# A change to a kernel

A Trainium2 kernel in raw Bass. Each change is traced through the code before it is run; then its result is given, and at the end why.

## The inputs

From the reference program:

~~~python
kernel_name = 'mk_decoder_preln_d2_seqx_r8_778fd9'
~~~

The reference program's inputs, by name, type and shape:

~~~text
x: float32 [128, 64, 128]
ctx_1024: float32 [128, 64, 128]
mask_Bx1xS2_bk0: bool [128, 1, 64]
L0_attn_wq: float32 [128, 128]
L0_attn_bq: float32 [128]
L0_attn_wk: float32 [64, 128]
L0_attn_bk: float32 [64]
L0_attn_wv: float32 [64, 128]
L0_attn_bv: float32 [64]
L0_attn_wo: float32 [128, 128]
L0_attn_bo: float32 [128]
L0_attn_ln_g: float32 [128]
L0_attn_ln_b: float32 [128]
L0_xattn_Wq: float32 [128, 128]
L0_xattn_bq: float32 [128]
L0_xattn_Wk: float32 [128, 128]
L0_xattn_bk: float32 [128]
L0_xattn_Wv: float32 [128, 128]
L0_xattn_bv: float32 [128]
L0_xattn_We: float32 [128, 256]
L0_xattn_be: float32 [128]
L0_ffn_gamma: float32 [128]
L0_ffn_beta: float32 [128]
L0_ffn_w_q: float32 [2048, 128]
L0_ffn_keys: float32 [8, 32, 2, 128]
L0_ffn_key_in: float32 [1024, 128]
L0_ffn_key_out: float32 [1024, 128]
L1_attn_q_w: float32 [128, 128]
L1_attn_q_b: float32 [128]
L1_attn_k_w: float32 [128, 128]
L1_attn_k_b: float32 [128]
L1_attn_v_w: float32 [128, 128]
L1_attn_v_b: float32 [128]
L1_attn_o_w: float32 [128, 128]
L1_attn_o_b: float32 [128]
L1_xattn_W_out: float32 [128, 128]
L1_xattn_scale: float32 []
L1_xattn_log_C: float32 []
L1_ffn_router_w: float32 [128, 8]
L1_ffn_up_w: float32 [8, 128, 512]
L1_ffn_down_w: float32 [8, 512, 128]
~~~

## The kernel

This version passes the check below. Parts that the changes do not touch are left out, as marked.

~~~python
from contextlib import ExitStack
import numpy as np
import concourse.bass as bass
from concourse import mybir
P = 128
SEQ = 64
HEADS = 16
DH = P // HEADS
PAIRS = HEADS // 2
SETS = 2
PER_SET = HEADS // SETS
PARTS = 3
# ... lines 13 to 16 left out
NKEY = 32
BLOCK = 32
PH = 8
TOPK = 8
NEXP = NKEY * NKEY
CHUNKS = NEXP // P
# ... lines 23 to 47 left out
        self.t, self.u, self.pair = t, u, pair
    def now(self, base=0):
        return self.t + (base + 1)
    def before(self, n, base=0):
        return self.t + (base + 1 - n)
# ... lines 53 to 58 left out
def need(eng, sem, value):
    if isinstance(value, int) and value <= 0:
        return
    eng.wait_ge(sem, value)
def tile_col(block, T):
    return block.rearrange("p (t o) -> p t o", o=1)[:, T.t, :]
def staggered(nc, eng, tiles, segments, unrolled=0):
    lag = max(l for l, _ in segments)
    peel = max(lag + 2 + lag % 2, unrolled)
    for s in range(peel):
        for l, seg in segments:
            if s >= l:
                seg(Tile(s - l, (s - l) % 2, (s - l) // 2))
    with nc.Fori(peel // 2, tiles // 2, engines=[eng.engine]) as i:
        for u in range(2):
            for l, seg in segments:
                seg(Tile(2 * i + (u - l), (u - l) % 2, i + (u - l) // 2))
    for s in range(tiles, tiles + lag):
        for l, seg in segments:
            if s - l < tiles:
                seg(Tile(s - l, (s - l) % 2, (s - l) // 2))
def build(nc, x, ctxT, ctx, mask, consts, rows, cols, wq0, wk0, wv0, wo0, xWq, xWk, xWvT, xWeT, wqk, keysT, key_inT,
          key_out, wq1, wk1, wv1, wo1, wout, scal, router, up, down, out):
    NT = x.shape[0] // P
    NG = NT // GROUP
    with ExitStack() as es:
        def sb(name, shape, dt=F32):
            return es.enter_context(nc.sbuf_tensor(name, shape, dt))
        def sem(name):
            return es.enter_context(nc.semaphore(name))
# ... lines 89 to 99 left out
        Mk = sb("Mk", [P, 2 * PH * NKEY])
# ... lines 101 to 128 left out
        ident = C("ident")
        WORK = 19200
        work_space = ExitStack()
        w8 = work_space.enter_context(nc.sbuf_tensor("w8", [P, 2 * NEXP], F32))
# ... lines 133 to 139 left out
        kin = w8[:, 0:NEXP]
        kout = w8[:, 1024:2048].rearrange("p (c d) -> p c d", c=CHUNKS)
        top = [0]
        def carve(n):
            a = top[0]
            top[0] += n
            assert top[0] <= WORK, top[0]
            return work[:, a:a + n]
# ... lines 148 to 170 left out
        rqk = carve(2 * PH * P).rearrange("p (n d) -> p n d", n=2 * PH)
        rkey = carve(2 * PH * NKEY).rearrange("p (n d) -> p n d", n=2 * PH)
# ... lines 173 to 192 left out
        NS = PH * NKEY
        BEST = 2 * PH * TOPK
# ... lines 195 to 198 left out
        DIFF = carve(2 * (BEST + 2 * NS)).rearrange("p (u n) -> p u n", u=2)
        EX = carve(2 * (BEST + 5 * NS)).rearrange("p (u n) -> p u n", u=2)
        V8 = carve(2 * BEST).rearrange("p (u n k) -> p u n k", u=2, k=TOPK)
        CD = carve(PH * PAIRED).rearrange("p (h n) -> p h n", h=PH)
        T8 = carve(2 * PH * TOPK).rearrange("p (u h k) -> p u h k", u=2, k=TOPK)
# ... lines 204 to 218 stand in the diff
        def keys_diff(u):
            return DIFF[:, u, BEST:].rearrange("p (s h k) -> p s h k", s=2, h=PH)
        def keys_of(u):
            return EX[:, u, BEST:BEST + 2 * NS].rearrange("p (s h k) -> p s h k", s=2, h=PH)
        def best_of(u):
            return EX[:, u, 0:BEST].rearrange("p (s h k) -> p s h k", s=2, h=PH)
        def terms_of(u):
            return EX[:, u, BEST + NS:BEST + 5 * NS].rearrange("p (n h k) -> p n h k", n=4, h=PH)
        WIDE_Y, REST, DEEP_X = 1, 2, 3
        FAR = 2.0 ** 100
        NEXT_BELOW = 1.0 - 2.0 ** -24
        chosen_terms = XY[:, 2:6].rearrange("p n h k -> p (n h) k")
# ... lines 231 to 237 stand in the diff
        RING = 2
        SLOTS = 4
        STEPS = 2 * MOE
        AHEAD = 4
# ... lines 242 to 260 left out
        h_up = sb("h_up", [P, RING, 2, WIDE], F32R)
        w_low, d_low = sb("w_low", [P, MOE, HID], F32R), sb("d_low", [P, MOE, HC, P], F32R)
        h_low = sb("h_low", [P, RING, 2, WIDE], F32R)
        assert RING * 2 * WIDE == after_aTg
        sb("routing_work", [P, lg_end - after_aTg])
        a_up, a_low = sb("a_up", [P, 2, WIDE], F32R), sb("a_low", [P, 2, WIDE], F32R)
        gT = sb("gates_turned", [P, 2, WIDE])
        prod, acc, GB = sb("weighted", [P, WIDE]), sb("summed", [P, 2, WIDE]), sb("gates_spread", [P, SLOTS, WIDE])
        assert lg_end + (7 + SLOTS) * WIDE >= attn_end
        w_up, d_up = sb("w_up", [P, MOE, HID], F32R), sb("d_up", [P, MOE, HC, P], F32R)
        assert lg_end + 4 * WIDE + 2 * MOE * HID + (5 + SLOTS) * WIDE <= WORK
        gate_rows = nc.dram_tensor("gate_rows", [NT // QUAD, MOE, WIDE], F32).ap()
        ps = es.enter_context(nc.psum_tensor("ps", [P, 8, 512], F32))
        def bank(b, a, n=P):
            return ps[:, b, a:a + n]
        psS = ps[:, 0:2, :].rearrange("p b (n k) -> p (b n) k", k=SEQ)
        psPT = ps[:, 2:4, :]
        psST = ps[:, 0:2, :]
# ... lines 279 to 285 left out
        psOh = ps[:, 7, 0:PAIRS * 2 * (DH + 1)].rearrange("p (i b d) -> p i b d", i=PAIRS, b=2)
        def group_bank(b, n=P):
            return ps[:, b, 0:GROUP * n].rearrange("p (t d) -> p t d", t=GROUP)
        psE, psVT, psSx, psVx, psAx, psXT, psXO = (group_bank(0), group_bank(1), group_bank(2, SEQ), group_bank(3), group_bank(4),
                                                   group_bank(5), group_bank(6))
        psAg, psYg = [group_bank(4), group_bank(5)], [group_bank(6), group_bank(7)]
        psRg = [group_bank(6, MOE), group_bank(7, MOE)]
        psBN = group_bank(7)
        psTurn, psRoute = group_bank(6), group_bank(6, MOE)
# ... lines 295 to 301 stand in the diff
        psD = [bank(4 + n, 0, WIDE) for n in range(2)]
        gates_of = t64[:, 0:8, :].rearrange("p n t -> p (n t)")[:, 0:2 * QUAD * MOE].rearrange("p (u t n) -> p u t n", u=2, t=QUAD)
        psGT = ps[0:MOE, 7, 0:WIDE]
        psB = bank(7, 0, WIDE).rearrange("p (t d) -> p t d", t=QUAD)
        cTv = cT[:, :].rearrange("p (t b q) -> p t b q", b=2, q=SEQ)
        cTt = cT[:, :].rearrange("p (t d) -> p t d", d=P)
        xTt = xT_all.rearrange("p (t d) -> p t d", d=P)
        cT_quad = cT[:, :].rearrange("p (t d) -> p t d", d=WIDE)
        xs_quad = xs[:, :, :].rearrange("p (s t) d -> p s t d", t=QUAD)
        xs_g, o_g, xT_g, cT_g = by_group(xs), by_group(o_all), by_group(xTt), by_group(cTt)
# ... lines 312 to 322 left out
        phase = sem("phase_ready")
# ... lines 324 to 347 left out
        cand_ready, cand_seen, far_ready, rest_ready, terms_ready = (
            sem("candidates_ready"), sem("candidates_seen"), sem("far_ready"), sem("rest_ready"), sem("terms_ready"))
        rank_seen, keys_turned = sem("rank_seen"), sem("keys_turned")
        less_second, in2_ready, top_ready, hot_ready = (
            sem("less_second"), sem("in_top2_ready"), sem("top_ready"), sem("one_hot_ready"))
# ... lines 353 to 360 stand in the diff
        up_done, hid_ready, h_up_ready, h_split, down_done = (
            sem("up_done"), sem("hidden_ready"), sem("hidden_up_ready"), sem("hidden_split"), sem("down_done"))
        gb_in = [sem(f"gates_spread{n}_in") for n in range(SLOTS)]
        prod_ready, acc_done, back_done, out_ready = sem("prod_ready"), sem("acc_done"), sem("back_done"), sem("out_ready")
        PHASE = dict(attn0=1, norm0=2, out0=3, cross0=4, memory=5, attn1=6, cross1=7, routing=8, experts=9)
# ... lines 366 to 374 left out
        def _(sp):
# ... lines 376 to 390 left out
            for n in range(X_PARTS):
                part = slice(n * NT // X_PARTS, (n + 1) * NT // X_PARTS)
                sp.dma_start(xs[:, part, :], xv[:, part, :]).then_inc(x_in[n], 16)
            for dst, src in loads:
                sp.dma_start(dst, src).then_inc(loaded, 16)
            sp.dma_start(cT[:, :], ctxT).then_inc(ctx_loaded, 16)
            sp.wait_ge(phase, PHASE["norm0"])
            sp.dma_start(kin, key_inT).then_inc(tables, 16)
# ... lines 399 to 404 stand in the diff
            sp.wait_ge(phase, PHASE["cross1"])
            ctx_v, ctxT_v = ctx.rearrange("(t p) d -> t p d", p=P), ctxT.rearrange("p (t c) -> t p c", c=P)
            def ctx_load(T):
                need(sp, vb_ready, T.before(2, ATTN["cross1"]))
                sp.dma_start(ctile[:, T.u, :], ctx_v[T.t]).then_inc(ctx_in[T.u], 16)
            def keys_load(T):
                need(sp, sT_done, T.before(2))
                sp.dma_start(ctx_keys[:, T.u, :], ctxT_v[T.t]).then_inc(keys_in[T.u], 16)
            staggered(nc, sp, NT, [(0, ctx_load), (0, keys_load)])
            ov = out.rearrange("(t p) d -> p t d", p=P)
            def keep_gate_rows(T):
                sp.wait_ge(gT_ready, T.now())
                sp.dma_start(gate_rows[T.t], gT[0:MOE, T.u, :]).then_inc(rows_out, 16)
            def spread_gates(T):
                sp.wait_ge(rows_out, T.step(16, 16))
                for e in range(MOE):
                    need(sp, prod_ready, T.step(MOE, e + 1 - SLOTS))
                    sp.dma_start(GB[:, e % SLOTS, :], gate_rows[T.t, e].unsqueeze(0).to_broadcast([P, WIDE])).then_inc(gb_in[e % SLOTS], 16)
            def store(T):
                sp.wait_ge(out_ready, T.now())
                sp.dma_start(ov.rearrange("p (s t) d -> p s t d", t=QUAD)[:, T.t], xs_quad[:, T.t]).then_inc(stored, 16)
            staggered(nc, sp, NT // QUAD, [(0, keep_gate_rows), (0, spread_gates), (2, store)])
            sp.wait_ge(stored, 16 * (NT // QUAD))
        @block.gpsimd
        def _(pool):
# ... lines 430 to 437 left out
            pool.tensor_tensor(part_rows, ident[:, 0:PARTS], ident[:, SEQ:SEQ + PARTS], ALU.add)
            pool.tensor_copy(bias_parts[:, 0], R("bv0")).then_inc(bias_step, 1)
            pool.wait_ge(bias_step, 1)
            pool.tensor_tensor(bias_rest[:, 0], R("bv0"), bias_parts[:, 0], ALU.subtract).then_inc(bias_step, 1)
# ... lines 442 to 444 left out
            pool.tensor_tensor(bias_rest[:, 1], bias_rest[:, 0], bias_parts[:, 1], ALU.subtract).then_inc(bias_step, 1)
# ... lines 446 to 451 left out
            pool.tensor_tensor(bias_rest[:, 0], bias_rest[:, 0], bias_rest[:, 2], ALU.add).then_inc(bias_step, 1)
            pool.wait_ge(bias_step, 6)
            pool.tensor_tensor(bias_b[:, :], bias_b[:, :], bias_rest[:, 0], ALU.add).then_inc(bias_ready, 1)
# ... lines 455 to 464 left out
            def add_output_bias(T):
                pool.wait_ge(xn_ready, T.now(NORM["attn0"]))
                pool.tensor_tensor(xs[:, T.t, :], xs[:, T.t, :], R("bo0"), ALU.add).then_inc(x_biased, 1)
            pool.wait_ge(phase, PHASE["attn0"])
            staggered(nc, pool, NT, [(0, spread(ATTN["attn0"])), (0, add_output_bias)])
# ... lines 470 to 472 left out
            def moments(T):
# ... lines 474 to 481 left out
                pool.tensor_tensor(total, st[:, :, 1], st[:, :, 4], ALU.add)
                pool.tensor_tensor(apart, st[:, :, 1], st[:, :, 4], ALU.subtract)
                pool.tensor_tensor(square, st[:, :, 2], st[:, :, 5], ALU.add).then_inc(moment_step, 1)
# ... lines 485 to 487 left out
                pool.tensor_scalar(square, square, 1.0 / P, EPS, ALU.mult, ALU.add).then_inc(moment_step, 1)
# ... lines 489 to 491 left out
                pool.tensor_tensor(square, square, apart, ALU.add).then_inc(moment_step, 1)
# ... lines 493 to 499 left out
            staggered(nc, pool, NG, [(0, moments)])
            pool.wait_ge(phase, PHASE["memory"])
            def candidates(T):
# ... lines 503 to 506 left out
                pool.tensor_tensor(CD[:, :, 0:TOP2 * TOPK].rearrange("p h (i j) -> p h i j", i=TOP2),
                                   x[:, :, 0:TOP2].unsqueeze(3).to_broadcast([P, PH, TOP2, TOPK]),
                                   y.unsqueeze(2).to_broadcast([P, PH, TOP2, TOPK]), ALU.mult)
                pool.tensor_tensor(CD[:, :, TOP2 * TOPK:].rearrange("p h (i j) -> p h i j", i=DEEP),
                                   x[:, :, TOP2:].unsqueeze(3).to_broadcast([P, PH, DEEP, TOP2]),
                                   y[:, :, 0:TOP2].unsqueeze(2).to_broadcast([P, PH, DEEP, TOP2]), ALU.mult).then_inc(cand_ready, 1)
            def terms(T):
                u = T.u
# ... lines 515 to 530 stand in the diff
                pool.tensor_tensor(deep, rest, second[:, 1], ALU.mult).then_inc(terms_ready, 1)
# ... lines 532 to 539 stand in the diff
            def ctx_values(T):
                u = T.u
                pool.wait_ge(ctx_in[u], T.pair * 16 + 16)
                need(pool, pv_done, T.before(2, ATTN["cross1"]))
                need(pool, w_split, T.before(LATER + 1))
# ... lines 545 to 557 left out
            def lower_weights(T):
# ... lines 559 to 562 left out
                pool.tensor_tensor(w_low_parts[:, T.t], up_parts[:, T.t], w_up_parts[:, T.t], ALU.subtract)
                pool.tensor_tensor(d_low_parts[:, T.t], down_parts[:, T.t], d_up_parts[:, T.t], ALU.subtract).then_inc(w_split, 1)
            staggered(nc, pool, NT, [(0, ctx_values), (LATER, lower_weights)])
        @block.scalar
        def _(act):
            act.wait_ge(loaded, 16 * N_LOADS)
            act.activation(sc[:, 2:3], sc[:, 1:2], ACT.Exp).then_inc(bound_ready, 1)
            act.activation(maskq_b[:, :], C("mask_q"), ACT.Copy)
            act.activation(maskk_b[:, :, :].rearrange("p g c -> p (g c)"), C("mask_k"), ACT.Copy).then_inc(masks_ready, 1)
            act.wait_ge(folds_done, 1)
            act.activation(small[:, A1, :], bank(0, 0), ACT.Copy)
            act.activation(small[:, A2, :], bank(0, P), ACT.Copy)
            act.activation(sc[:, 30:31], bank(5, 0, 1), ACT.Copy)
            act.activation(Mk[:, :], ps[:, 1, :], ACT.Copy).then_inc(folds_ready, 1)
# ... lines 577 to 579 left out
            def copy_aT(base, projected, projected_base):
                def seg(T):
                    act.wait_ge(aT_raw, T.now(base))
                    need(act, projected, T.before(2, projected_base))
                    act.activation(aT[:, T.u, :], psA, ACT.Copy).then_inc(aT_ready, 1)
# ... lines 585 to 590 left out
            def copy_probsT(base, half):
                def seg(T):
# ... lines 593 to 595 left out
                    act.activation(PT[:, T.u, half * 512:half * 512 + 512], psPT[:, half, :], ACT.Copy).then_inc(turned_ready, 1)
# ... lines 597 to 611 left out
            def copy_v(base):
                def seg(T):
                    act.wait_ge(v_done, T.now(base))
                    need(act, pv_done, T.before(2, base))
                    for h in range(2):
                        part = slice(SEQ * h, SEQ * h + SEQ)
                        ins = act.activation(VBp[part, T.u, :, :, h, 0:DH], psV[part, :].rearrange("p (b i d) -> p b i d", b=2, i=PAIRS), ACT.Copy)
# ... lines 619 to 628 left out
            def copy_oT(base):
                def seg(T):
                    act.wait_ge(oT_done, T.now(base))
                    need(act, y_done, T.before(2, PROJ["cross1"]))
                    act.activation(OT[:, T.u, :], psOT, ACT.Copy).then_inc(oT_ready, 1)
# ... lines 634 to 636 left out
            act.wait_ge(phase, PHASE["attn0"])
            b0 = ATTN["attn0"]
            staggered(nc, act, NT, [(6, copy_probsT(b0, 1)), (5, exps(b0)), (2, copy_aT(NORM["attn0"], v_done, b0)), (0, scaled_rows),
# ... lines 640 to 647 left out
            staggered(nc, act, NG, [(0, squares)])
# ... lines 649 to 653 left out
            staggered(nc, act, NG, [(1, copy_ints)])
            deviations(5)
            act.wait_ge(phase, PHASE["cross0"])
            def copy_xnT(T):
                act.wait_ge(aT_raw, T.now(NORM["cross0"]))
                need(act, e_done, T.before(2))
                act.activation(aTg[:, T.u], psAx, ACT.Copy).then_inc(aT_ready, 1)
# ... lines 661 to 668 left out
            def x_exps(T):
# ... lines 670 to 672 left out
                act.activation(Vt[:, u], psVx, ACT.Copy).then_inc(v_ready, 1)
# ... lines 674 to 680 left out
            def copy_pT(T):
                act.wait_ge(pT_raw, T.now())
                need(act, xo_done, T.before(2))
                act.activation(PBT[:, T.u], psXT, ACT.Copy).then_inc(pT_ready, 1)
# ... lines 685 to 691 left out
            def keep_xT(T):
                act.wait_ge(bn_raw, T.now())
                act.activation(xT_g[:, T.t], psBN, ACT.Copy).then_inc(bn_ready, 1)
            staggered(nc, act, NG, [(1, copy_xnT), (3, copy_pT), (2, x_exps), (1, entangle), (6, keep_xT), (5, normed_rows)])
# ... lines 696 to 698 left out
            act.activation(KI.rearrange("p (j i) -> p i j", j=NKEY), kin.rearrange("p (i j) -> p i j", j=NKEY), ACT.Copy).then_inc(keys_turned, 1)
            deviations(6, 1)
            act.wait_ge(phase, PHASE["memory"])
            def normed(T):
                need(act, sim_done, T.before(2))
                act.activation(xb[:, T.u, :], xTt[:, T.t, :], ACT.Identity, scale=sc[:, 13:14], bias=sc[:, 14:15])\
                    .then_inc(xb_ready, 1)
            def key_exps(T):
# ... lines 707 to 709 left out
                act.activation(EX[:, T.u, 0:BEST + 2 * NS], DIFF[:, T.u], ACT.Exp).then_inc(ex_ready, 1)
            def exps_before_gelu(T):
                if T.u == 1:
                    key_exps(T)
            def exps_after_gelu(T):
                if T.u == 0:
                    key_exps(T)
            def best_one_hot(T):
                act.wait_ge(d_ready, T.now())
                need(act, scaled_ready, T.before(2))
                act.activation(hots[:, :, T.u], keys_diff(T.u), ACT.Relu, scale=FAR, bias=1.0).then_inc(top_ready, 1)
            def scaled_one_hots(T):
                u = T.u
                act.wait_ge(hot_ready, T.now())
                act.wait_ge(rz_ready, T.now())
                need(act, sides_ready, T.before(1))
                for h in range(PH):
                    ins = act.activation(one_hot_sides[:, :, :, h, :], one_hots_of(u)[:, :, :, h, :], ACT.Copy, scale=RZ[:, u, h:h + 1])
                ins.then_inc(scaled_ready, 1)
            def above_floor(T):
                u = T.u
                act.wait_ge(floor_ready, T.now())
                act.wait_ge(terms_ready, T.now())
                need(act, xy_ready, T.before(1))
                for h in range(PH):
# ... lines 735 to 744 stand in the diff
            b1 = ATTN["attn1"]
            staggered(nc, act, NT, [(3, copy_probsT(b1, 1)), (0, copy_aT(NORM["attn1"], v_done, b1)), (5, turned_output), (2, exps(b1)),
                                    (0, copy_k("attn1")), (0, copy_q("attn1")), (1, copy_v(b1)), (2, copy_probsT(b1, 0))])
            deviations(8)
            act.wait_ge(experts_in, 32)
            for e in range(0, MOE, 2):
                act.activation(w_up[:, e:e + 2].rearrange("p e h -> p (e h)"), up_w[:, e:e + 2].rearrange("p e h -> p (e h)"), ACT.Copy)
            for e in range(0, MOE, 2):
                ins = act.activation(d_up[:, e:e + 2].rearrange("p e c d -> p (e c d)"),
                                     down_w[:, e:e + 2].rearrange("p e c d -> p (e c d)"), ACT.Copy)
            ins.then_inc(w_step, 1)
            act.wait_ge(phase, PHASE["cross1"])
# ... lines 757 to 765 left out
            staggered(nc, act, NT, [(2, tanhs), (4, copy_oT(OUTT["cross1"])), (2, bounded_exps)])
            deviations(9)
            act.wait_ge(phase, PHASE["routing"])
            def keep_aT(g, bank):
                act.wait_ge(aT_raw, NORM["routing"] + g + 1)
                act.activation(cT_g[:, g], bank, ACT.Copy).then_inc(aT_ready, 1)
# ... lines 772 to 782 left out
            def upper_half(T, k):
# ... lines 784 to 786 left out
                act.activation(h_up[:, n], hid[n], ACT.Copy).then_inc(h_up_ready, 1)
# ... lines 788 to 798 left out
            staggered(nc, act, NT // QUAD, [(0, of(gelu, 0)), (0, of(upper_half, 0)), (0, between)], unrolled=BESIDE + 1)
        @block.tensor
        def _(pe):
# ... lines 802 to 806 left out
            for n in range(2 * PH):
# ... lines 808 to 812 left out
            def transposed(base, banks):
                def seg(T):
                    pe.wait_ge(xn_ready, T.now(base))
                    need(pe, aT_ready, T.before(len(banks), base))
                    for t in range(GROUP):
                        ins = pe.transpose(banks[T.u % len(banks)][:, t, :], xng[:, T.u, t, :], ident)
                    ins.then_inc(aT_raw, 1)
                return seg
            def transposed_beside_q(name, nbase):
                base = ATTN[name]
                def seg(T):
# ... lines 824 to 827 left out
                    pe.transpose(psA, xn[:, T.u, :], ident).then_inc(aT_raw, 1)
# ... lines 829 to 884 left out
            def scoresT(base):
                def seg(T):
                    u = T.u
                    pe.wait_ge(keys_in[u], T.pair * 16 + 16)
# ... lines 889 to 935 left out
            def outputT(base, nbase):
                def seg(T):
                    pe.wait_ge(o_ready, T.now(base))
                    if base == ATTN["cross1"]:
                        need(pe, oT_ready, T.before(1, OUTT["cross1"]))
                        pe.sem_inc(pe_seen, 1)
                        for b in range(2):
                            for h in range(2):
                                side = slice(SEQ * h, SEQ * h + SEQ)
                                ins = pe.matmul(psOT[side, SEQ * b:SEQ * b + SEQ], O[side, T.u, 0, SEQ * b:SEQ * b + SEQ], ident[side, side],
                                                start=True, stop=True)
                    else:
                        need(pe, oT_ready, T.before(1, OUTT["attn1"]))
                        pe.wait_ge(kc_ready, T.ahead(4, base, NT))
                        ins = pe.transpose(psOT1, O[:, T.u, 0], ident)
# ... lines 951 to 963 left out
            pe.wait_ge(phase, PHASE["attn0"])
            pe.wait_ge(bias_ready, 1)
            n0 = NORM["attn0"]
            staggered(nc, pe, NT, [(0, transposed_beside_q("attn0", n0)), (2, project_v("attn0", n0, small[:, WV0, :], bias_b)),
                                   (1, project_q("attn0", n0, wq0_s)), (4, values_of_pairs(b0)), (3, probsT(b0, 0)),
                                   (0, project_k("attn0", n0, wk0_s)), (3, probsT(b0, 1)), (1, scores(b0, False))])
            pe.wait_ge(phase, PHASE["out0"])
# ... lines 971 to 976 left out
            staggered(nc, pe, NG, [(1, transposed(NORM["out0"], psAg)), (2, project_ints)])
            pe.wait_ge(phase, PHASE["cross0"])
# ... lines 979 to 986 left out
            def x_scores(T):
# ... lines 988 to 997 left out
                for t in range(GROUP):
                    ins = pe.transpose(psVx[:, t, :], VT[:, u, t, :], ident)
                ins.then_inc(v_raw, 1)
            def x_probsT(T):
                pe.wait_ge(p_ready, T.now())
                need(pe, pT_ready, T.before(1))
                for t in range(GROUP):
                    ins = pe.transpose(psXT[:, t, :], PB[:, T.u, t, :], ident)
# ... lines 1006 to 1013 left out
            def turn_rows_bn(T):
                pe.wait_ge(bn_xn, T.now())
                need(pe, bn_ready, T.before(1))
                for t in range(GROUP):
                    ins = pe.transpose(psBN[:, t, :], yg[:, T.u, t, :], ident)
                ins.then_inc(bn_raw, 1)
            staggered(nc, pe, NG, [(2, x_scores), (1, transposed(NORM["cross0"], [psAx])), (6, turn_rows_bn), (3, x_probsT), (1, entangled),
                                   (3, x_values)])
            pe.wait_ge(phase, PHASE["memory"])
            pe.wait_ge(tables, 16 * (1 + P // NKEY))
            pe.wait_ge(keys_turned, 1)
            def key_scores(T):
                pe.wait_ge(xb_ready, T.now())
                need(pe, d_ready, T.before(1))
                need(pe, back_ready, T.before(5))
# ... lines 1029 to 1036 stand in the diff
                pe.wait_ge(sides_ready, T.now())
                need(pe, back_ready, T.before(1))
                pe.sem_inc(pe_seen, 1)
                for n in range(BLOCK):
                    for g in range(P // BLOCK):
# ... lines 1042 to 1060 stand in the diff
            staggered(nc, pe, NT, [
                (7, out_project(oT_ready, OUTT["attn1"], PROJ["attn1"], lambda u: OT[:, u, :], small[:, WO1, :], (vb_ready, 4, b1))),
                (4, values_of_pairs(b1)), (2, project_v("attn1", n1, small[:, WV1, :], None)), (3, probsT(b1, 0)), (5, outputT(b1, n1)),
                (0, transposed_beside_q("attn1", n1)), (3, probsT(b1, 1)), (1, scores(b1, True)), (0, project_k("attn1", n1, wk1_s[:, :])),
                (0, project_q("attn1", n1, wq1_s[:, :]))])
            b2 = ATTN["cross1"]
            pe.wait_ge(phase, PHASE["cross1"])
            n2 = NORM["cross1"]
            def place_q(T):
                pe.wait_ge(xn_ready, T.now(n2))
                need(pe, aT_ready, T.before(1, n2))
                pe.transpose(psXQ, xn[:, T.u, :], ident).then_inc(aT_raw, 1)
            staggered(nc, pe, NT, [
                (5, out_project(oT_ready, OUTT["cross1"], PROJ["cross1"], lambda u: OT[:, u, :], small[:, WOUT, :])), (3, values_of_heads(b2)),
                (0, place_q), (1, scoresT(b2)), (3, outputT(b2, n2))])
            pe.wait_ge(phase, PHASE["routing"])
            def turn_rows(g, bank):
                pe.wait_ge(xn_ready, NORM["routing"] + g + 1)
                for t in range(GROUP):
                    ins = pe.transpose(bank[:, t, :], cT_g[:, g, t, :], ident)
# ... lines 1081 to 1117 left out
            def turn_gates(T):
# ... lines 1119 to 1121 left out
                for t in range(QUAD):
                    ins = pe.transpose(psGT[:, t * P:t * P + P], gates_of[:, T.u, t, :], ident)
# ... lines 1124 to 1136 left out
            def back(T):
# ... lines 1138 to 1140 left out
                for t in range(QUAD):
                    ins = pe.transpose(psB[:, t, :], acc[:, T.u, t * P:t * P + P], ident)
# ... lines 1143 to 1162 left out
            staggered(nc, pe, NT // QUAD, [(1, ups(0)), (2, downs(STEPS - 2)), (1, ups(1)), (2, downs(STEPS - 1)), (1, turn_first), (0, turn_later),
                                           (1, between(2, 10)), (2, back), (1, between(10, STEPS))])
        @block.vector
        def _(dve):
            seen = [0]
            def rsqrt(dst, src, width=NT):
                seen[0] += 1
                dve.tensor_scalar(t64[:, 0, 0:width], src, EPS, None, ALU.add).then_inc(var_ready, 1)
# ... lines 1171 to 1276 left out
            dve.sem_inc(phase, 1)
            def quantised_rows(T):
# ... lines 1279 to 1281 left out
                dve.tensor_scalar(xn[:, u, :], xn[:, u, :], MAGIC, -MAGIC, ALU.add, ALU.add).then_inc(xn_step, 1)
# ... lines 1283 to 1314 left out
            def less_maxima(base, g):
                def seg(T):
# ... lines 1317 to 1319 left out
                    dve.tensor_tensor(set_of(PQ, T.u, g), psS[:, heads, :],
                                      mx[:, T.u, heads].unsqueeze(2).to_broadcast([P, PER_SET, SEQ]), ALU.subtract).then_inc(less_max, 1)
# ... lines 1322 to 1342 left out
            def add_output(T):
                dve.wait_ge(y_done, T.now(PROJ["cross1"]))
                dve.tensor_tensor(xs[:, T.t, :], psXY, xs[:, T.t, :], ALU.add).then_inc(y_used, 1)
            def biased_output(T):
                need(dve, res_ready, T.before(2))
                dve.wait_ge(y_done, T.now(PROJ["attn1"]))
                dve.tensor_tensor(ytmp[:, T.u, :], psY, R("bo1"), ALU.add).then_inc(y_used, 1)
            def add_biased(T):
                dve.wait_ge(y_used, T.now(PROJ["attn1"]))
                dve.tensor_tensor(xs[:, T.t, :], xs[:, T.t, :], ytmp[:, T.u, :], ALU.add).then_inc(res_ready, 1)
# ... lines 1353 to 1365 left out
            dve.sem_inc(phase, 1)
# ... lines 1367 to 1388 left out
            dve.sem_inc(phase, 1)
            quant_g, back_g = group_cols(s_in[:, 0, :]), group_cols(s_in[:, 1, :])
            def quantised_output(T):
                u = T.u
                need(dve, aT_raw, T.before(2, NORM["out0"]))
                for t in range(GROUP):
                    ins = dve.tensor_scalar(xng[:, u, t, :], o_g[:, T.t, t, :], quant_g[:, T.t, t:t + 1], MAGIC, ALU.mult, ALU.add)
                ins.then_inc(xn_ready, 1)
            def scaled_projection(T):
                dve.wait_ge(y_done, T.now(PROJ["out0"]))
                for t in range(GROUP):
                    ins = dve.scalar_tensor_tensor(out=xs_g[:, T.t, t, :], in0=psYg[T.u][:, t, :], scalar=back_g[:, T.t, t:t + 1],
                                                   in1=xs_g[:, T.t, t, :], op0=ALU.mult, op1=ALU.add)
# ... lines 1402 to 1408 left out
            staggered(nc, dve, NG, [(0, quantised_output), (2, scaled_projection), (3, stats_of_added)])
# ... lines 1410 to 1413 left out
            dve.sem_inc(phase, 1)
            def x_maxima(T):
# ... lines 1416 to 1420 left out
                dve.tensor_tensor(SX[:, u], psSx, xden[:, 0, u, :].unsqueeze(2).to_broadcast([P, GROUP, SEQ]), ALU.subtract)\
                    .then_inc(nmx_ready, 1)
            def x_sums(T):
                u = T.u
                dve.wait_ge(p_ready, T.now())
                dve.tensor_reduce(xden[:, 1, u, :], PB[:, u], X, ALU.add).then_inc(rden_ready, 1)
                dve.wait_ge(rden_ready, T.now())
                dve.reciprocal(xden[:, 2, u, :], xden[:, 1, u, :]).then_inc(xrec_ready, 1)
            def add_cross(T):
# ... lines 1430 to 1432 left out
                for t in range(GROUP):
                    ins = dve.scalar_tensor_tensor(out=xs_g[:, T.t, t, :], in0=psXO[:, t, :], scalar=xden[:, 2, u, t:t + 1],
                                                   in1=xs_g[:, T.t, t, :], op0=ALU.mult, op1=ALU.add)
# ... lines 1436 to 1444 left out
            staggered(nc, dve, NG, [(2, x_maxima), (7, feature_stats), (3, x_sums), (4, add_cross), (0, normed_groups(NORM["cross0"]))])
# ... lines 1446 to 1453 left out
            dve.tensor_tensor(sc[:, 14:15], K("beta"), sc[:, 29:30], ALU.subtract)
            dve.drain()
            dve.sem_inc(phase, 1)
            sim = psSim.rearrange("p (n k) -> p n k", k=NKEY)
            def top_keys(T):
# ... lines 1459 to 1461 left out
                for n in range(2 * PH):
                    ins = dve.max(V8[:, T.u, n, :], sim[:, n, :])
                ins.then_inc(v8_ready, 1)
            def less_best(T):
# ... lines 1466 to 1469 left out
                dve.tensor_tensor(keys_diff(u), sim.rearrange("p (s h) k -> p s h k", s=2), top.to_broadcast([P, 2, PH, NKEY]),
                                  ALU.subtract).then_inc(d_ready, 1)
            def best_less(T):
# ... lines 1473 to 1476 left out
                dve.tensor_tensor(best_diff(u), best, best[:, :, :, 0:1].to_broadcast([P, 2, PH, TOPK]), ALU.subtract)\
                    .then_inc(best_less_ready, 1)
            def top_pairs(T):
# ... lines 1480 to 1482 left out
                for h in range(PH):
                    ins = dve.max(T8[:, T.u, h, :], CD[:, h, :])
                ins.then_inc(t8_ready, 1)
            def pair_floors(T):
# ... lines 1487 to 1489 left out
            def pair_sums(T):
                need(dve, rz_ready, T.before(2))
                dve.wait_ge(t8_ready, T.now())
                dve.tensor_reduce(Z[:, T.u, :], T8[:, T.u], X, ALU.add).then_inc(z_ready, 1)
            def pair_shares(T):
                need(dve, scaled_ready, T.before(2))
                dve.wait_ge(z_ready, T.now())
                dve.reciprocal(RZ[:, T.u, :], Z[:, T.u, :]).then_inc(rz_ready, 1)
            def chosen(T):
# ... lines 1499 to 1503 left out
            def turn_sides(T):
                dve.wait_ge(xy_ready, T.now())
                dve.wait_ge(scaled_ready, T.now())
                need(dve, spread_done, T.before(2))
                dve.transpose(XT[:, T.u], x_side)
# ... lines 1509 to 1521 stand in the diff
            def stats_with_memory(T):
# ... lines 1523 to 1530 stand in the diff
            bias_columns("bq1", "bk1")
            dve.drain()
            dve.sem_inc(phase, 1)
            b1 = ATTN["attn1"]
            staggered(nc, dve, NT, [(0, normed_beside_spread(NORM["attn1"])), (5, head_sums(b1)), (8, add_biased), (5, normalised(b1, OUTT["attn1"])),
# ... lines 1536 to 1541 left out
            dve.sem_inc(phase, 1)
# ... lines 1543 to 1562 left out
            staggered(nc, dve, NT, [(0, normed_rows(NORM["cross1"])), (1, spread_queries), (5, add_output), (5, stats_of_sum), (3, normalised_heads)])
            row_moments()
            rsqrt(rs[:, :], var)
            dve.sem_inc(phase, 1)
            def normed_in_place(g):
                for t in range(GROUP):
                    ins = dve.tensor_scalar(cT_g[:, g, t, :], xs_g[:, g, t, :], mean_g[:, g, t:t + 1], rs_g[:, g, t:t + 1],
                                            ALU.subtract, ALU.mult)
# ... lines 1571 to 1577 left out
            def less_largest(tiles):
                n = tiles.stop - tiles.start
                dve.drain()
                dve.tensor_tensor(le[:, tiles], lg[:, tiles], l8[:, tiles, 0:1].to_broadcast([P, n, MOE]), ALU.subtract).then_inc(lg_less_max, 1)
                dve.tensor_tensor(lw[:, tiles], lg[:, tiles], l8[:, tiles, MOE_K - 1:MOE_K].to_broadcast([P, n, MOE]), ALU.is_ge)
            def shares(n, tiles):
# ... lines 1584 to 1588 left out
                dve.tensor_reduce(lz[:, 0, tiles], lw[:, tiles], X, ALU.add)
# ... lines 1590 to 1594 left out
            def halves(T):
# ... lines 1596 to 1600 left out
                dve.tensor_tensor(a_low[:, u, :], cT_quad[:, T.t, :], a_up[:, u, :].bitcast(F32), ALU.subtract).then_inc(a_split, 1)
# ... lines 1602 to 1631 left out
            def lower_half(T, k):
# ... lines 1633 to 1635 left out
                dve.tensor_tensor(h_low[:, n], hid[n], h_up[:, n].bitcast(F32), ALU.subtract).then_inc(h_split, 1)
            def added(T, e):
# ... lines 1638 to 1641 left out
                else:
                    dve.tensor_tensor(acc[:, T.u, :], acc[:, T.u, :], prod[:, :], ALU.add).then_inc(acc_done, 1)
# ... lines 1644 to 1661 left out
            def add_experts(T):
                dve.wait_ge(back_done, T.now())
                dve.tensor_tensor(xs_quad[:, T.t], xs_quad[:, T.t], psB, ALU.add).then_inc(out_ready, 1)
# ... lines 1665 to 1740 left out
~~~

## The check

Each version is built for the chip and then run in the instruction-level simulator with its race detector on. The run must end, and the outputs must be finite and agree with the reference within bounds. A version can fail by a data race, a semaphore race, a deadlock, NaN or inf, wrong values, a read of memory that it has not written, or a refusal by the build. The simulator fills memory that was never written with NaN and refuses most reads of bytes that still belong to an earlier tile.

## Change 1, to the kernel above

~~~diff
--- before.py
+++ after.py
@@ -204,15 +204,16 @@
         Z = carve(2 * PH).rearrange("p (u h) -> p u h", u=2)
         FLOOR = carve(2 * PH).rearrange("p (u h) -> p u h", u=2)
         RZ = carve(2 * PH).rearrange("p (u h) -> p u h", u=2)
-        hots = carve(3 * 2 * NS).rearrange("p (r s h k) -> p s r h k", r=3, s=2, h=PH)
-        IN2 = hots[:, :, 2]
+        hots = carve(4 * 2 * NS).rearrange("p (r s h k) -> p s r h k", r=4, s=2, h=PH)
+        IN2 = [hots[:, :, 2 + u] for u in range(2)]
         KI = carve(NEXP)
         sides = carve(8 * NS)
         XY = sides.rearrange("p (k n h) -> p n h k", n=8, h=PH)
         XT = carve(2 * NEXP).rearrange("p (u k t) -> p u k t", u=2, k=NKEY)
         YT = carve(2 * NEXP).rearrange("p (u k t) -> p u k t", u=2, k=NKEY)
         WT = carve(NEXP)
-        HT = carve(2 * NEXP).rearrange("p (u c d) -> p u c d", u=2, c=CHUNKS)
+        HT = carve(2 * NEXP).rearrange("p (u n) -> p u n", u=2)
+        XH = carve(2 * P).rearrange("p (u d) -> p u d", u=2)
         HG = w8[:, 0:NEXP].rearrange("p (c d) -> p c d", c=CHUNKS)
         def best_diff(u):
             return DIFF[:, u, 0:BEST].rearrange("p (s h k) -> p s h k", s=2, h=PH)
@@ -231,7 +232,7 @@
         one_hot_sides = sides.rearrange("p (k a r h) -> p a r h k", a=4, r=2, h=PH)[:, 0:4:3]
         x_side, y_side = [sides.rearrange("p (k a n) -> p k a n", k=NKEY, a=4)[:, :, a:4:2] for a in range(2)]
         def one_hots_of(u):
-            return hots[:, :, u:3:2 - u]
+            return hots[:, :, u:4:2]
         HC = HID // P
         QUAD = 4
         WIDE = QUAD * P
@@ -295,7 +296,7 @@
         psW = ps[:, 0:2, :].rearrange("p q (k t) -> p q k t", k=NKEY)
         psABOVE = ps[:, 2:4, :].rearrange("p q (n h k) -> p (q n) h k", n=2, h=PH)
         psG = ps[:, 4:6, :].rearrange("p b (c d) -> p (b c) d", d=P)
-        psH = ps[:, 6:8, :].rearrange("p b (c d) -> p (b c) d", d=P)
+        psH = ps[:, 6:8, :]
         psM = bank(4, 0)
         psSim = ps[:, 0, :]
         psU = [ps[:, 2 * n:2 * n + 2, :] for n in range(RING)]
@@ -353,8 +354,9 @@
         scaled_ready, best_less_ready = sem("scaled_one_hots_ready"), sem("best_less_ready")
         share_ready, xy_ready, sides_ready, spread_done, back_ready, back_turned = (
             sem("share_ready"), sem("xy_ready"), sem("sides_ready"), sem("spread_done"), sem("back_ready"), sem("back_turned"))
-        h_done, h_ready, hg_ready, m_done = sem("h_done"), sem("h_ready"), sem("hg_ready"), sem("m_done")
+        h_done, h_ready, gated_ready, hg_ready, m_done = sem("h_done"), sem("h_ready"), sem("gated_ready"), sem("hg_ready"), sem("m_done")
         y_used_x, y_used_m = sem("xout_used"), sem("memory_used")
+        raw_in = [sem("raw_tile0_in"), sem("raw_tile1_in")]
         lg_done, lg_ready, lg_less_max, le_ready = sem("lg_done"), sem("lg_ready"), sem("lg_less_max"), sem("le_ready")
         a_step, a_split, w_step, w_split = sem("a_step"), sem("a_split"), sem("w_step"), sem("w_split")
         g_turned, gT_ready, g_ready, rows_out = sem("gates_turned_done"), sem("gates_turned_ready"), sem("gates_taken"), sem("gate_rows_out")
@@ -399,6 +401,11 @@
             for j in range(P // NKEY):
                 sp.dma_start(kout[NKEY * j:NKEY * j + NKEY], key_out.rearrange("(a c j) d -> j a c d", a=NKEY, c=CHUNKS)[j])\
                     .then_inc(tables, 16)
+            sp.wait_ge(phase, PHASE["memory"])
+            def raw_tile(T):
+                need(sp, h_done, T.before(2))
+                sp.dma_start(XH[:, T.u, :], xTt[:, T.t, :]).then_inc(raw_in[T.u], 16)
+            staggered(nc, sp, NT, [(0, raw_tile)])
             sp.wait_ge(phase, PHASE["attn1"])
             sp.dma_start(up_w, up.rearrange("e p h -> p e h")).then_inc(experts_in, 16)
             sp.dma_start(down_w, down.rearrange("e (c p) d -> p e c d", p=P)).then_inc(experts_in, 16)
@@ -515,16 +522,15 @@
                 x, y = keys_of(u)[:, 0], keys_of(u)[:, 1]
                 second = best_of(u)[:, :, :, 1:2].to_broadcast([P, 2, PH, NKEY])
                 rest, deep, wide = [terms_of(u)[:, n] for n in (REST, DEEP_X, WIDE_Y)]
-                need(pool, hot_ready, T.before(1))
-                need(pool, scaled_ready, T.before(1))
-                pool.tensor_tensor(IN2, keys_of(u), second, ALU.subtract).then_inc(less_second, 1)
+                need(pool, scaled_ready, T.before(2))
+                pool.tensor_tensor(IN2[u], keys_of(u), second, ALU.subtract).then_inc(less_second, 1)
                 pool.tensor_tensor(wide, y, second[:, 0], ALU.mult)
                 pool.wait_ge(less_second, T.now())
                 pool.sem_inc(rank_seen, 1)
-                pool.tensor_scalar(IN2, IN2, 0.0, None, ALU.is_ge).then_inc(in2_ready, 1)
+                pool.tensor_scalar(IN2[u], IN2[u], 0.0, None, ALU.is_ge).then_inc(in2_ready, 1)
                 pool.wait_ge(in2_ready, T.now())
                 pool.sem_inc(rank_seen, 1)
-                pool.tensor_scalar(rest, IN2[:, 0], -1.0, 1.0, ALU.mult, ALU.add).then_inc(far_ready, 1)
+                pool.tensor_scalar(rest, IN2[u][:, 0], -1.0, 1.0, ALU.mult, ALU.add).then_inc(far_ready, 1)
                 pool.wait_ge(far_ready, T.now())
                 pool.tensor_tensor(rest, rest, x, ALU.mult).then_inc(rest_ready, 1)
                 pool.wait_ge(rest_ready, T.now())
@@ -532,8 +538,13 @@
             def second_one_hot(T):
                 pool.wait_ge(far_ready, T.now())
                 pool.wait_ge(top_ready, T.now())
-                pool.tensor_tensor(IN2, IN2, hots[:, :, T.u], ALU.subtract).then_inc(hot_ready, 1)
-            staggered(nc, pool, NT, [(0, candidates), (1, second_one_hot), (0, terms)])
+                pool.tensor_tensor(IN2[T.u], IN2[T.u], hots[:, :, T.u], ALU.subtract).then_inc(hot_ready, 1)
+            def gated(T):
+                u = T.u
+                pool.wait_ge(h_ready, T.now())
+                pool.wait_ge(back_ready, T.now())
+                pool.tensor_tensor(HT[:, u], WT, HT[:, u], ALU.mult).then_inc(gated_ready, 1)
+            staggered(nc, pool, NT, [(0, candidates), (3, gated), (1, second_one_hot), (0, terms)])
             pool.wait_ge(phase, PHASE["attn1"])
             staggered(nc, pool, NT, [(0, spread(ATTN["attn1"]))])
             pool.wait_ge(phase, PHASE["cross1"])
@@ -735,10 +746,14 @@
                     ins = act.activation(psABOVE[:, :, h, :], terms_of(u)[:, :, h, :], ACT.Relu, scale=FAR, bias=FLOOR[:, u, h:h + 1])
                 ins.then_inc(share_ready, 1)
             def hidden(T):
-                need(act, hg_ready, T.before(2))
+                need(act, back_turned, T.before(2))
                 act.wait_ge(h_done, T.now())
-                act.activation(HT[:, T.u], psH, ACT.Gelu).then_inc(h_ready, 1)
-            staggered(nc, act, NT, [(0, normed), (2, exps_before_gelu), (5, hidden), (2, exps_after_gelu), (2, best_one_hot), (3, above_floor),
+                act.activation(HT[:, T.u].rearrange("p (b n) -> p b n", b=2), psH, ACT.Gelu).then_inc(h_ready, 1)
+            def copy_gated(T):
+                act.wait_ge(back_turned, T.now())
+                need(act, m_done, T.before(1))
+                act.activation(HG, psG, ACT.Copy).then_inc(hg_ready, 1)
+            staggered(nc, act, NT, [(0, normed), (2, exps_before_gelu), (5, hidden), (2, exps_after_gelu), (2, best_one_hot), (6, copy_gated), (3, above_floor),
                                     (3, scaled_one_hots)])
             deviations(7)
             act.wait_ge(phase, PHASE["attn1"])
@@ -1029,8 +1044,9 @@
                 pe.matmul(psSim, xb[:, T.u, :], Mk[:, :], start=True, stop=True).then_inc(sim_done, 1)
             def hidden(T):
                 need(pe, h_ready, T.before(1))
-                for c in range(CHUNKS):
-                    ins = pe.matmul(psH[:, c, :], KI[:, c * P:c * P + P], xTt[:, T.t, :], start=True, stop=True)
+                pe.wait_ge(raw_in[T.u], T.pair * 16 + 16)
+                for b in range(2):
+                    ins = pe.matmul(psH[:, b, :], XH[:, T.u, :], KI[:, b * WIDE:b * WIDE + WIDE], start=True, stop=True)
                 ins.then_inc(h_done, 1)
             def spread_heads(T):
                 pe.wait_ge(d_ready, T.ahead(4, 0, NT))
@@ -1042,19 +1058,19 @@
                         rows = slice(BLOCK * g, BLOCK * g + BLOCK)
                         ins = pe.matmul(psW[rows, n // 16, :, n % 16], XT[rows, T.u, :, n], YT[rows, T.u, :, n], start=True, stop=True)
                 ins.then_inc(spread_done, 1)
-            def turn_weights(T):
-                pe.wait_ge(back_ready, T.now())
+            def turn_gated(T):
+                pe.wait_ge(gated_ready, T.now())
                 need(pe, hg_ready, T.before(1))
                 need(pe, y_used_m, T.before(1))
                 for c in range(CHUNKS):
-                    ins = pe.transpose(psG[:, c, :], WT[:, c * P:c * P + P], ident)
+                    ins = pe.transpose(psG[:, c, :], HT[:, T.u, c * P:c * P + P], ident)
                 ins.then_inc(back_turned, 1)
             def mixed(T):
                 pe.wait_ge(hg_ready, T.now())
                 for c in range(CHUNKS):
                     ins = pe.matmul(psM, HG[:, c, :], kout[:, c, :], start=c == 0, stop=c == CHUNKS - 1)
                 ins.then_inc(m_done, 1)
-            staggered(nc, pe, NT, [(6, mixed), (0, key_scores), (4, hidden), (5, turn_weights), (4, spread_heads)])
+            staggered(nc, pe, NT, [(7, mixed), (0, key_scores), (6, turn_gated), (4, hidden), (4, spread_heads)])
             b1 = ATTN["attn1"]
             pe.wait_ge(phase, PHASE["attn1"])
             n1 = NORM["attn1"]
@@ -1509,13 +1525,8 @@
                 dve.transpose(YT[:, T.u], y_side).then_inc(sides_ready, 1)
             def turn_back(T):
                 dve.wait_ge(spread_done, T.now())
-                need(dve, back_turned, T.before(1))
+                need(dve, gated_ready, T.before(1))
                 dve.transpose(WT, psW.rearrange("p q k t -> p k q t")).then_inc(back_ready, 1)
-            def gated(T):
-                dve.wait_ge(h_ready, T.now())
-                dve.wait_ge(back_turned, T.now())
-                need(dve, m_done, T.before(1))
-                dve.tensor_tensor(HG, psG, HT[:, T.u], ALU.mult).then_inc(hg_ready, 1)
             def add_memory(T):
                 dve.wait_ge(m_done, T.now())
                 dve.tensor_tensor(xs[:, T.t, :], psM, xs[:, T.t, :], ALU.add).then_inc(y_used_m, 1)
@@ -1523,8 +1534,8 @@
                 dve.wait_ge(y_used_m, T.now())
                 dve.sem_inc(x_seen, 1)
                 dve.bn_stats(st_all[:, T.t, :], xs[:, T.t, :])
-            staggered(nc, dve, NT, [(2, top_pairs), (0, top_keys), (2, pair_floors), (2, pair_sums), (7, stats_with_memory), (0, less_best), (3, chosen), (5, gated),
-                                    (3, turn_sides), (4, turn_back), (5, add_memory), (2, pair_shares), (0, best_less)])
+            staggered(nc, dve, NT, [(2, top_pairs), (0, top_keys), (2, pair_floors), (2, pair_sums), (8, stats_with_memory), (0, less_best), (3, chosen),
+                                    (3, turn_sides), (4, turn_back), (6, add_memory), (2, pair_shares), (0, best_less)])
             row_moments()
             rsqrt(rs[:, :], var)
             blank_values("vones_pairs")
~~~

### Trace

1. Hunks in order.
 - `hots` grows from 3 to 4 sets and `IN2` becomes a list of two. `HT` is flattened. `XH` (256 floats) is new, and `one_hots_of` is restrided.
 - `psH` keeps banks 6-7 in a new view. `gated_ready` and `raw_in[2]` are new semaphores.
 - SP gains `raw_tile`. Pool's `terms` and `second_one_hot` use `IN2[u]`, and Pool gains `gated` at lag 3.
 - ACT `hidden` waits on `back_turned`, and `copy_gated` arrives at lag 6.
 - PE `hidden` swaps operands, `turn_gated` (lag 6) replaces `turn_weights` (5), and `mixed` goes from 6 to 7.
 - DVE loses `gated`, `turn_back` waits on `gated_ready`, `add_memory` goes from 5 to 6 and the stats from 7 to 8.

2. Space. Printed carves from DIFF on, with PAIRED = 2*8+6*2 = 28: 1280+2816+256+224+128+48+2048 (hots)+1024+2048+2048+2048+1024+2048+256 = 17296 floats against WORK = 19200. Does `rqk`+`rkey` (2560) add to this? The old printed sum of 16528+2560 = 19088 would then leave 112 floats for every left-out carve, so a restart of `top` in the left-out lines is probable, though not printed. Lines 195-198 may hold more carves; 1904 floats stay free for them. The full total cannot be formed.

3. `hots`: the view is p s r h k. `IN2[0]` is r=2 and `IN2[1]` is r=3. `u:4:2` gives r=0,2 for u=0 and r=1,3 for u=1, which are the best one-hot and its own second. The shape stays 2 by 2, as `one_hot_sides` wants.

4. `IN2[u]` reuse. Tile 2 writes r=2 after `need(pool, scaled_ready, T.before(2))`, value 1, so ACT has finished tile 0's `scaled_one_hots`. That segment waited for `hot_ready` of tile 0, so Pool's in-place subtract is also finished. `far_ready` guards the subtract from the read into `rest`. Reuse is closed.

5. The wait also used to protect `terms_of(u)`. Formerly scaled(T-1) implied `sides_ready` of T-2 and hence `xy_ready` of T-2. The new value only implies T-3. Can `wide` of tile T overwrite what ACT or DVE reads for T-2? ACT issues `above_floor(T-2)` before `scaled_one_hots(T-2)` in strict FIFO, and the latter's completion is awaited. For DVE's `chosen` (left out), `terms_of` begins at BEST+NS, which is y inside `keys_of`. `key_exps(T)` overwrites that y, and its ACT predecessors imply only `xy_ready` T-3, so a `chosen` that reads the four terms needs an order inside lines 707-709. `candidates(T)` consumes `key_exps(T)` and precedes `terms(T)` on Pool, so the same order would carry over. Those deciding lines are left out; nothing printed shows a race.

6. New matmul layout. Out = lhsT.T @ rhs, with XH [d, token] and KI [d, n], gives psH [token, n]; b=0 is n 0..511 in bank 6 and b=1 is bank 7, 2048 bytes each. WT after the 32-block transpose is [token, k*32+row]. The old PE transpose of chunk c paired WT columns c*P.. with KI columns c*P.., so the n order agrees. `HT*WT` is element by element, and transposing chunk c gives [n, token], the layout HG had before. Both banks use `start=True` once, so no group is disturbed.

7. `XH`. Who writes it before the first read? `raw_tile(0)` with +16 on `raw_in[0]`, and PE waits for 16. Tile 2 needs `h_done` >= 1, then PE waits for 32; tile 3 uses `raw_in[1]` with `h_done` >= 2. One DMA is in flight per semaphore, as the Trainium skill asks for DMA counts shared between transfers. The source `xT_g` is written by ACT `keep_xT` in cross0; DVE's `feature_stats` at lag 7 follows before phase memory, though its wait is left out. PE read the same array as fp32 partner of KI, so the SP copy is plain.

8. HT, WT, HG. ACT writes HT[0] for tile 2 after `back_turned` >= 1, so PE has read tile 0's product. Pool waits for `h_ready` and `back_ready`, then writes HT in place. DVE rewrites WT for tile 1 after `gated_ready` >= 1. ACT rewrites HG for tile 1 after `m_done` >= 1. HG shares bytes with `kin`, whose reader was the KI copy on ACT before `keys_turned`, which PE awaited. Pool operands WT and HT are in SBUF, so the ban on PSUM for GpSimd is respected.

9. Banks 4 and 5. `turn_gated(1)` waits for `hg_ready` >= 1 and `y_used_m` >= 1, so ACT's read of psG and DVE's read of psM are over. `mixed(0)` waits for `hg_ready` >= 1 before writing bank 4. PE issues mixed(0) then turn_gated(1) at step 7. No two engines meet in a bank.

10. Deadlock, step 10. PE: mixed(3), key_scores(10), turn_gated(4), hidden(6), spread(6). mixed(3) needs hg_ready(3), from ACT step 9. That ACT segment needs turn_gated(3) of PE step 9, which needs gated(3) (Pool step 6) and y_used_m(2). DVE's add_memory(2) is in its step 8 and needs mixed(2), the head of PE step 9. To reach that head PE needs spread(4) in step 8, which needs d_ready(8), sent by DVE step 8 before add_memory. No cycle.

11. Pool in the same band. gated(4) at Pool step 7 needs hidden(4) (ACT step 9) and turn_back(4) (DVE step 8). turn_back(4) needs gated(3), Pool step 6, which needs hidden(3), ACT step 8. second_one_hot(6) follows gated(4) and feeds scaled(6) at ACT step 9, after hidden(4). key_exps(7), being odd, runs before that Gelu, but candidates(7) is all it feeds. turn_gated before PE hidden(6) needs only earlier-step results.

12. Start and tail. For tile 0, `need` values of 0 or less are skipped. The last tile N-1: Gelu, gated, turn_gated, copy_gated, mixed, add_memory, stats at lag 8, each with an exact count. Peels are 10 on PE (lag 7) and on DVE (lag 8), 8 on ACT, 6 on Pool, all even, so tile parity holds. DVE's stats come two steps after add_memory and wait for `y_used_m`.

13. Weighing. No fault is established. The riskiest access is Pool's earlier rewrite of `terms_of(u)`, resting on left-out ordering before `key_exps`; next comes the carve total. The riskiest printed new access, the in-place product in HT, is closed by `need(act, back_turned, T.before(2))`. The forecast is a pass.

Verdict before the run: it passes the check (chance of passing: 79 in 100).

### Result

The version passed the check. It also gave the right result on a Trainium2 chip.

## Why change 1 passed

A near version deadlocked:

~~~text
DeadlockException: Deadlock detected!
simulate(): machine quiescent with 7 timeline(s) still parked — deadlock:
  Core 0: ACT waits for PE, PE waits for ACT.
  The program has branches, so an instruction said to be still to come may never run.
  Core 0: ACT is stuck at I-2082 (Activation, kernel.py:755): back_turned (Sem216) is 0 and must be >= 1. PE I-4900 (Matmult, kernel.py:1066) would add 1, but comes 10 instructions after I-4889, where PE is stuck; 11 more instructions would add to it.
[cut]
~~~

From that version to this one:

~~~diff
--- before.py
+++ after.py
@@ -754,5 +754,5 @@
                 need(act, m_done, T.before(1))
                 act.activation(HG, psG, ACT.Copy).then_inc(hg_ready, 1)
-            staggered(nc, act, NT, [(0, normed), (6, copy_gated), (2, exps_before_gelu), (5, hidden), (2, exps_after_gelu), (2, best_one_hot), (3, above_floor),
+            staggered(nc, act, NT, [(0, normed), (2, exps_before_gelu), (5, hidden), (2, exps_after_gelu), (2, best_one_hot), (6, copy_gated), (3, above_floor),
                                     (3, scaled_one_hots)])
             deviations(7)
@@ -1071,5 +1071,5 @@
                     ins = pe.matmul(psM, HG[:, c, :], kout[:, c, :], start=c == 0, stop=c == CHUNKS - 1)
                 ins.then_inc(m_done, 1)
-            staggered(nc, pe, NT, [(7, mixed), (0, key_scores), (4, hidden), (6, turn_gated), (4, spread_heads)])
+            staggered(nc, pe, NT, [(7, mixed), (0, key_scores), (6, turn_gated), (4, hidden), (4, spread_heads)])
             b1 = ATTN["attn1"]
             pe.wait_ge(phase, PHASE["attn1"])
~~~

The near version closes a loop between PE and ACT, and this version orders its segments so that the loop is open. PE `hidden(T)` waits on `h_ready` from ACT's Gelu of the previous tile, and ACT `copy_gated` waits on `back_turned` from PE's `turn_gated`.

At step 6 the near version's ACT list put `(6, copy_gated)` before `(5, hidden)`. `copy_gated(0)` waited for `back_turned` >= 1 ahead of Gelu of tile 1. PE ran `hidden(2)` before `turn_gated(0)`, and `need(pe, h_ready, T.before(1))` asks for 2, which only that Gelu gives.

The message names ACT at `back_turned` 0 and PE I-4900 behind I-4889, where PE is stuck. It does not name PE's semaphore; `h_ready` at `hidden(2)` is likely.

Here `(5, hidden)` precedes `(6, copy_gated)` on ACT, and `(6, turn_gated)` precedes `(4, hidden)` on PE. Gelu of tile 1 waits only for `h_done` 2 from PE step 5. `turn_gated(0)` needs `gated(0)`, fed by Gelu of tile 0 at ACT step 5. By the printed waits either move alone breaks this loop (not run).

The deciding rule comes from the code: each engine's list is its program order, so no wait may precede work its producer needs. The skill pages state strict FIFO for ScalarE and program order for matmuls.

The trace in hindsight. Steps 10 to 12 decided it, but they traced PE steps 8 to 10 and never set ACT's `copy_gated` against its Gelu at step 6, where the near version stopped. Step 11's last sentence, "turn_gated before PE hidden(6) needs only earlier-step results", is the nearest reason.

Step 11 is false in "candidates(7) is all it feeds": Pool's `terms(7)` also reads `keys_of(u)` and `best_of(u)` in `EX`.

Step 5 rested on left-out `key_exps` waits, step 2 on left-out carves and an unprinted `PAIRED`, step 7 on the `feature_stats` wait, and step 10 on the left-out body of `ahead`. The build settles the space doubt; the pass shows no race over `terms_of` in the simulator.

To carry over. When work moves between engines so that two in-order queues wait on each other at different lags, write out both segment lists for the first step where both waits are live. Check that neither wait stands ahead of what the other engine needs to satisfy it.
